# A change to a kernel

A Trainium2 kernel in raw Bass. Each change is traced through the code before it is run; then its result is given, and at the end why.

## The inputs

The reference program's inputs, by name, type and shape:

~~~text
x: float32 [8, 1024, 512]
ctx_1024: float32 [8, 1024, 512]
g_xattn: float32 [1]
g_ffn: float32 [1]
L0_xattn_w_q: float32 [512, 512]
L0_xattn_w_k: float32 [512, 512]
L0_xattn_w_v: float32 [512, 512]
L0_ffn_W1: float32 [2048, 512]
L0_ffn_b1: float32 [2048]
L0_ffn_W2: float32 [512, 2048]
L0_ffn_b2: float32 [512]
~~~

## The kernel

This version passes the check below. Parts that the changes do not touch are left out, as marked.

~~~python
from contextlib import ExitStack
import math
import concourse.bass as bass
from concourse import mybir
ALU = mybir.AluOpType
ACT = mybir.ActivationFunctionType
AX = mybir.AxisListType
F32 = mybir.dt.float32
F16 = mybir.dt.float16
I32 = mybir.dt.int32
RMAX = bass.bass_isa.ReduceOp.max
RADD = bass.bass_isa.ReduceOp.add
P = 128
HI, LO = 0, 1
PASSES = ((HI, HI), (LO, HI), (HI, LO))
def gated_block(nc, x, ctxT, g_xattn, g_ffn, wqT, wkT, wv, w1T, b1c, w2T, b2, out):
    B, _, DC, S = ctxT.shape
    N, D = x.shape
    FC = b1c.shape[1]
    NT = N // P
    TB = S // P
    BODY = 2 * TB
    TURNS = NT // BODY
    GT = 4
    NG = NT // GT
    EPS = 1e-5
    NEG = -3.0e38
    XN = 2.0 ** 10
    TOP = 2.0 ** 13
    T_DOWN = 2.0 ** -18
    V_DOWN = 2.0 ** -22
    P_UP = 2.0 ** 14
    G_TOP = 2.0 ** 14
    TINY = 2.0 ** -40
# ... lines 35 to 37 left out
    with es:
        def sb(name, shape, dt=F32):
            return es.enter_context(nc.sbuf_tensor(name, shape, dt))
        def ps(name, shape, dt=F32):
            return es.enter_context(nc.psum_tensor(name, shape, dt))
        def sem(name):
            return es.enter_context(nc.semaphore(name))
# ... lines 45 to 50 left out
        xnT = sb("xnT", [P, 2, 2, DC, 2 * P], F16)
        x_ring = sb("x_ring", [P, 8, D])
        xn32 = sb("xn32", [P, 2, D])
        xn_s = sb("xn_s", [P, 2, 2, D], F16)
# ... lines 55 to 60 left out
        WR = 3
        WCH = 1024
# ... lines 63 to 67 left out
        ident = sb("ident", [P, P], F16)
# ... lines 69 to 92 left out
        x2_in = raw[:, :].rearrange("p (t d) -> p t d", d=D)
        yT = ctx_s[:, 0, :, :, :].rearrange("p a c s -> p (a c s)") \
            .rearrange("p (g a c n) -> p g a c n", g=2, a=2, c=DC)
        v_old = v_s[:, 0, :, :, :].rearrange("p a t d -> p (a t d)")
        g_s = v_old[:, 0:4 * 2 * 512].rearrange("p (r a n) -> p r a n", r=4, a=2)
        y_out = v_old[:, 4096:8192].bitcast(F32).rearrange("p (t d) -> p t d", d=D)
        s_ps = ps("s_ps", [P, S])
        pT_ps = ps("pT_ps", [P, 2, S], F16)
        v_ps = ps("v_ps", [P, D])
        t_ps = ps("t_ps", [P, 2, 2 * P])
        o_ps = ps("o_ps", [P, D])
        xT_ps = ps("xT_ps", [P, 2, DC, P], F16)
        pT32 = pT_ps[:, :, :].rearrange("p a n -> p (a n)").bitcast(F32)
        a_ps = y_ps = [s_ps[:, 0:D], s_ps[:, D:2 * D], pT32[:, 0:D], pT32[:, D:2 * D]]
        h_ps = [v_ps[:, :], t_ps[:, :, :].rearrange("p a n -> p (a n)")]
        x_in = [sem(f"x_in{i}") for i in range(8)]
        ctx_in = sem("ctx_in")
        w_qk_in = [sem(f"w_qk_in{c}") for c in range(DC)]
        w_v_in, small_in = sem("w_v_in"), sem("small_in")
        consts = sem("consts")
        a_mm, amax, amax_all = sem("a_mm"), sem("amax"), sem("amax_all")
        wmax, wmax_all = sem("wmax"), sem("wmax_all")
        link = sem("link")
        wv_scaled, wv_hi, wv_split = sem("wv_scaled"), sem("wv_hi"), sem("wv_split")
        a_scaled, a_hi, a_split = sem("a_scaled"), sem("a_hi"), sem("a_split")
        tanh_done = sem("tanh_done")
        ctx_max, ctx_max_all, ctx_scaled = sem("ctx_max"), sem("ctx_max_all"), sem("ctx_scaled")
        ctx_hi, ctx_split = sem("ctx_hi"), sem("ctx_split")
        bn_done, aggr_done, ln_var, ln_rstd = sem("bn_done"), sem("aggr_done"), sem("ln_var"), sem("ln_rstd")
        xn_ready, xn_hi, xn_lo = sem("xn_ready"), sem("xn_hi"), sem("xn_lo")
        x_tr, xT_ready = sem("x_tr"), sem("xT_ready")
        t_mm, t_hi, t_split = sem("t_mm"), sem("t_hi"), sem("t_split")
        v_mm, v_hi, v_split = sem("v_mm"), sem("v_hi"), sem("v_split")
        s_mm, s_masked, s_max, s_bias = sem("s_mm"), sem("s_masked"), sem("s_max"), sem("s_bias")
        p_exp, p_hi, p_split = sem("p_exp"), sem("p_hi"), sem("p_split")
        p_tr, pT_ready = sem("p_tr"), sem("pT_ready")
        pv_mm, o_inv, o_scaled, o_done = sem("pv_mm"), sem("o_inv"), sem("o_scaled"), sem("o_done")
        x2_stored = [sem(f"x2_stored{i}") for i in range(4)]
        w_loaded = [sem(f"w_loaded{i}") for i in range(WR)]
        w_summed, w_total, w_total_all, w_thresh = sem("w_summed"), sem("w_total"), sem("w_total_all"), sem("w_thresh")
        w_negs, w_ternary = sem("w_negs"), sem("w_ternary")
        x2_loaded = [sem(f"x2_loaded{i}") for i in range(8)]
        x2_biased = sem("x2_biased")
        h_mm, g_act, g_hi, g_split = sem("h_mm"), sem("g_act"), sem("g_hi"), sem("g_split")
        y_mm, y_done = sem("y_mm"), sem("y_done")
        y_stored = [sem(f"y_stored{i}") for i in range(4)]
        (C_TANH0, C_TANH1, C_G0, C_G1, C_WMAX, C_BMAX, C_MA, C_PA, C_PW, C_PG, C_SA, C_SW, C_SG,
         C_EA, C_FW, C_FG, C_TH1, C_NTH1, C_TH2, C_NTH2, C_CM, C_CP, C_CR, C_ALLA) = range(24)
        def col(c, n=1):
            return sc[:, c:c + n]
        C_ALLW, C_AMAX = C_ALLA + 2, C_ALLA + 4
        PRODUCTS = {-5: (0, 1), -4: (2,), -3: (3,)}
        A_SLOT, C_SLOT = -3, -2
        ctx_batches = ctxT
        LN_LEAD, XT_LEAD, T_LEAD = 5, 4, 2
        FIRST_SLOT = -LN_LEAD
        W_PLAN = {NT - 15: "SSS", NT - 14: "SSS", NT - 13: "SSS", NT - 12: "SS", NT - 11: "TS", NT - 10: "TS",
                  NT - 9: "TS", NT - 8: "TS", NT - 7: "TS", NT - 6: "TT", NT - 5: "TT", NT - 4: "TT", NT - 3: "TT",
                  NT - 2: "TT", NT - 1: "T"}
        TOTAL_SLOTS = {NT - 12: 0, NT - 6: 1}
        FIRST_SPLITS = {-2: (0,), -1: (1, 2), 0: (3,)}
        CTX_SPLITS = {5: (0,), 6: (1, 2), 7: (3,)}
        def ctx_step(s):
            return s % TB
        W_CHUNKS = [(src, dst, k) for src, dst in ((w1T, w1_s), (w2T, w2_s)) for k in range(DC * FC * P // WCH)]
        NW = len(W_CHUNKS)
        W_STEPS = []
        for at, kinds in W_PLAN.items():
            for kind in kinds:
                W_STEPS.append((at, kind, sum(k == kind for _, k, _ in W_STEPS)))
        def w_turn(t, kind):
            return [(m, n) for m, (at, k, n) in enumerate(W_STEPS) if at == t and k == kind]
        def w_dst(n):
            _, dst, k = W_CHUNKS[n]
            return dst[:, :, :].rearrange("p a n -> p (a n)")[:, k * WCH:(k + 1) * WCH]
        LN_STEPS = (2, 4, 7, 10)
        XT_STEPS = (4, 6, 9, 12)
        block = es.enter_context(nc.Block())
        @block.sync
        def _(sp):
            def load_x(tile):
                sp.dma_start(x_ring[:, tile], x_tiles[tile]).then_inc(x_in[tile], 16)
            load_x(0)
            for c in range(DC):
                sp.dma_start(wqk_in[:, 0, c], wqT[:, c]).then_inc(w_qk_in[c], 16)
                sp.dma_start(wqk_in[:, 1, c], wkT[:, c]).then_inc(w_qk_in[c], 16)
                if c < 2:
                    load_x(c + 1)
            sp.dma_start(wv32, wv).then_inc(w_v_in, 16)
            sp.dma_start(raw[:, :], ctx_batches[0].rearrange("p c s -> p (c s)")).then_inc(ctx_in, 16)
            for t in range(3, 8):
                load_x(t)
            def load_ctx(batch):
                sp.wait_ge(ctx_split, 4 * batch)
                sp.dma_start(raw[:, :], ctx_batches[batch].rearrange("p c s -> p (c s)")).then_inc(ctx_in, 16)
            def load_weights(m):
                if m >= WR:
                    _, kind, n = W_STEPS[m - WR]
                    sp.wait_ge(w_summed if kind == "S" else w_ternary, n + 1)
                src, _, k = W_CHUNKS[W_STEPS[m][2]]
                sp.dma_start(w_in[:, m % WR], src[:, k * WCH:(k + 1) * WCH]).then_inc(w_loaded[m % WR], 16)
            def load_x2(tile, u):
                sp.dma_start(x2_in[:, u], out_tiles[tile]).then_inc(x2_loaded[u], 16)
            def slot(it, s, last=False):
                t = it * BODY + s
                if last:
                    for m, (at, _, _) in enumerate(W_STEPS):
                        if at == t:
                            load_weights(m)
                if not last or t + 7 < NT:
                    sp.wait_ge(o_done, t)
                    sp.dma_start(x_ring[:, (s + 7) % 8], x_tiles[t + 7]).then_inc(x_in[(s + 7) % 8], 16)
                sp.wait_ge(o_done, t)
                sp.dma_start(out_tiles[t - 1], x2_ring[:, (s - 1) % 4]).then_inc(x2_stored[(s - 1) % 4], 16)
                if s % TB == 7 and (not last or t + 9 < NT):
                    load_ctx(it * 2 + s // TB + 2)
            for i in range(4):
                sp.sem_inc(x2_stored[i], 16)
                sp.sem_inc(y_stored[i], 16)
            sp.sem_inc(y_done, GT)
            load_ctx(1)
            with sp.Fori(0, TURNS - 1) as it:
                for s in range(1, BODY + 1):
                    slot(it, s)
            for s in range(1, BODY + 1):
                slot(TURNS - 1, s, last=True)
                if s == BODY - 6:
                    sp.wait_ge(ctx_split, 4 * B)
                    for i in range(4):
                        sp.wait_ge(x2_stored[i], 2 * 16)
                        load_x2(i, i)
            for i in range(4):
                sp.wait_ge(x2_stored[i], 16 * (NT // 4 + 1))
            def group(it, gg, last=False):
                g = it * 2 + gg
                if not last or g + 1 < NG:
                    sp.wait_ge(y_done, (g + 1) * GT)
                    for i in range(GT):
                        load_x2(g * GT + GT + i, ((gg + 1) % 2) * GT + i)
                for i in range(GT):
                    sp.wait_ge(y_done, (g + 1) * GT + i + 1)
                    sp.dma_start(out_tiles[g * GT + i], y_out[:, i]).then_inc(y_stored[i], 16)
            with sp.Fori(0, NG // 2 - 1) as it:
                group(it, 0)
                group(it, 1)
            group(NG // 2 - 1, 0, last=True)
            group(NG // 2 - 1, 1, last=True)
            for i in range(4):
                sp.wait_ge(y_stored[i], 16 * (NG + 1))
        @block.gpsimd
        def _(pool):
            g = nc.gpsimd
            g.memset(ident[:, :], 0.0).then_inc(consts, 1)
            g.memset(causal[:, :], 0.0).then_inc(consts, 1)
            g.memset(minus_half[:, :], -0.5).then_inc(consts, 1)
            pool.wait_ge(consts, 3)
            g.affine_select(out=ident[:, :], in_=ident[:, :], compare_op=ALU.not_equal, fill=1.0, base=0,
                            pattern=[[-1, P]], channel_multiplier=1).then_inc(consts, 1)
            g.affine_select(out=causal[:, :], in_=causal[:, :], compare_op=ALU.is_ge, fill=NEG, base=0,
                            pattern=[[-1, P]], channel_multiplier=1).then_inc(consts, 1)
            pool.wait_ge(small_in, 64)
            def norm(it, s, ctx_batch=None):
                k = it * BODY + s + LN_LEAD
                r = (s + LN_LEAD) % 2
                pool.wait_ge(ln_var, k + 1)
                g.tensor_tensor(rstd[:, r:r + 1], var_s[:, r:r + 1], minus_half[:, :], ALU.pow).then_inc(ln_rstd, 1)
                pool.wait_ge(xn_hi, k + 1)
                if ctx_batch is not None:
                    pool.wait_ge(ctx_max, ctx_batch + 1)
                if s + LN_LEAD >= 2:
                    pool.wait_ge(x_tr, k - 1)
                g.tensor_tensor(xn_s[:, r, LO], xn32[:, r], xn_s[:, r, HI], ALU.subtract).then_inc(xn_lo, 1)
            def slot(it, s, last=False):
                t = it * BODY + s
                reduce_ctx = s > 0 and ctx_step(s) == 3 and (not last or t + TB < NT)
                if not last or t + LN_LEAD < NT + GT:
                    norm(it, s, it * 2 + s // TB + 1 if reduce_ctx else None)
                if last and t + LN_LEAD >= NT and t + LN_LEAD < NT + GT:
                    add_bias(t + LN_LEAD - NT, t + LN_LEAD - NT)
                if reduce_ctx:
                    g.partition_all_reduce(call[:, :], cmax[:, :], P, RMAX).then_inc(ctx_max_all, 1)
                if last and t in TOTAL_SLOTS:
                    w = TOTAL_SLOTS[t]
                    pool.wait_ge(w_total, w + 1)
                    g.partition_all_reduce(wtot[:, 2 + w:3 + w], wtot[:, w:w + 1], P, RADD).then_inc(w_total_all, 1)
            def add_bias(tile, u):
                pool.wait_ge(xn_ready, NT + tile + 1)
                g.tensor_tensor(x2_in[:, u], x2_in[:, u], b2_row[:, :], ALU.add).then_inc(x2_biased, 1)
            for s in range(FIRST_SLOT, 1):
                slot(0, s)
                if s == C_SLOT:
                    pool.wait_ge(ctx_max, 1)
                    g.partition_all_reduce(call[:, :], cmax[:, :], P, RMAX).then_inc(ctx_max_all, 1)
                if s == A_SLOT:
                    pool.wait_ge(wmax, 2)
                    g.partition_all_reduce(sc[:, C_ALLW:C_ALLW + 2], sc[:, C_WMAX:C_WMAX + 2], P,
                                           RMAX).then_inc(wmax_all, 1)
                    pool.wait_ge(amax, 1)
                    g.partition_all_reduce(sc[:, C_ALLA:C_ALLA + 2], sc[:, C_AMAX:C_AMAX + 2], P,
                                           RMAX).then_inc(amax_all, 1)
            with pool.Fori(0, TURNS - 1) as it:
                for s in range(1, BODY + 1):
                    slot(it, s)
            for s in range(1, BODY + 1):
                slot(TURNS - 1, s, last=True)
            def group(it, gg):
                for i in range(GT):
                    tile = it * 2 * GT + gg * GT + GT + i
                    r = i % 2
                    pool.wait_ge(ln_var, NT + tile + 1)
                    g.tensor_tensor(rstd[:, r:r + 1], var_s[:, r:r + 1], minus_half[:, :], ALU.pow).then_inc(ln_rstd, 1)
                    pool.wait_ge(xn_hi, NT + tile + 1)
                    pool.wait_ge(x_tr, NT + tile - 1)
                    g.tensor_tensor(xn_s[:, r, LO], xn32[:, r], xn_s[:, r, HI], ALU.subtract).then_inc(xn_lo, 1)
                    add_bias(tile, ((gg + 1) % 2) * GT + i)
            with pool.Fori(0, NG // 2 - 1) as it:
                group(it, 0)
                group(it, 1)
            group(NG // 2 - 1, 0)
        @block.scalar
        def _(act):
            a = nc.scalar
            act.dma_start(col(C_G0), g_xattn.partition_broadcast(P)).then_inc(small_in, 16)
            act.dma_start(col(C_G1), g_ffn.partition_broadcast(P)).then_inc(small_in, 16)
            act.dma_start(b1_s[:, :], b1c).then_inc(small_in, 16)
            act.dma_start(b2_row[:, :], b2.partition_broadcast(P)).then_inc(small_in, 16)
            act.wait_ge(small_in, 64)
            a.activation(col(C_TANH0, 2), col(C_G0, 2), ACT.Tanh).then_inc(tanh_done, 1)
            raw4 = raw[:, :].rearrange("p (c s) -> p c s", c=DC)
            def ctx_upper(batch, par, q):
                act.wait_ge(ctx_scaled, batch + 1)
                cols = slice(q * 2 * P, (q + 1) * 2 * P)
                a.activation(ctx_s[:, par, HI, :, cols], raw4[:, :, cols], ACT.Copy,
                             scale=csc[:, :]).then_inc(ctx_hi, 1)
            def softmax(it, s):
                t = it * BODY + s
                w = (s % TB + 1) * P
                r = s % 2
                act.wait_ge(s_bias, t + 1)
                act.wait_ge(p_split, t)
                a.activation(p32[:, 0:w], s_ps[:, 0:w], ACT.Exp, bias=ebias[:, r:r + 1],
                             scale=esc[:, (s // TB) % 2:(s // TB) % 2 + 1],
                             accum_out=rowsum[:, r:r + 1]).then_inc(p_exp, 1)
                act.wait_ge(p_exp, t + 1)
                act.wait_ge(p_tr, t)
                a.activation(p_s[:, HI, 0:w], p32[:, 0:w], ACT.Copy, scale=P_UP).then_inc(p_hi, 1)
            def sum_weight(m, n):
                act.wait_ge(w_loaded[m % WR], 16 * (m // WR + 1))
                a.activation(w_dst(n), w_in[:, m % WR], ACT.Abs, accum_out=wsum[:, n:n + 1]).then_inc(w_summed, 1)
            def slot(it, s, last=False):
                t = it * BODY + s
                if s >= 0 and (not last or t < NT):
                    softmax(it, s)
                if s >= -T_LEAD and (not last or t < NT - T_LEAD):
                    pr, h = ((s + T_LEAD) // 2) % 2, s % 2
                    act.wait_ge(t_mm, t + T_LEAD + 1)
                    a.activation(tT[:, pr, HI, 2 * h:2 * h + 2], t_ps[:, :, :], ACT.Copy,
                                 scale=T_DOWN).then_inc(t_hi, 1)
                if not last or t + LN_LEAD < NT + GT:
                    k = t + LN_LEAD
                    r = (s + LN_LEAD) % 2
                    act.wait_ge(xn_ready, k + 1)
                    if s + LN_LEAD >= 2:
                        act.wait_ge(x_tr, k - 1)
                    a.activation(xn_s[:, r, HI], xn32[:, r], ACT.Copy).then_inc(xn_hi, 1)
                if s > 0 and (not last or t + TB < NT):
                    for q in CTX_SPLITS.get(ctx_step(s), ()):
                        ctx_upper(it * 2 + s // TB + 1, (s // TB + 1) % 2, q)
                if s >= -1 and (not last or t + 1 < NT):
                    j, par = (s + 1) % TB, ((s + 1) // TB) % 2
                    act.wait_ge(v_mm, t + 2)
                    a.activation(v_s[:, par, HI, j], v_ps[:, :], ACT.Copy, scale=V_DOWN).then_inc(v_hi, 1)
                if s >= -XT_LEAD and (not last or t + XT_LEAD < NT + GT):
                    k = t + XT_LEAD
                    act.wait_ge(x_tr, k + 1)
                    if not last or k < NT:
                        pr, q = ((s + XT_LEAD) // 2) % 2, (s + XT_LEAD) % 2
                        dst = xnT[:, pr, :, :, q * P:(q + 1) * P]
                    else:
                        dst = yT[:, 0, :, :, (k - NT) * P:(k - NT + 1) * P]
                    a.activation(dst, xT_ps[:, :, :, :], ACT.Copy).then_inc(xT_ready, 1)
                for m, n in w_turn(t, "S") if last else ():
                    sum_weight(m, n)
            for s in range(FIRST_SLOT, 1):
                slot(0, s)
                if s == A_SLOT:
                    act.wait_ge(wv_scaled, 1)
                    a.activation(wv_s[:, HI], wv32, ACT.Copy, scale=col(C_SW)).then_inc(wv_hi, 1)
                    act.wait_ge(a_scaled, 1)
                    for m in range(DC):
                        a.activation(a_s[:, HI, m], a_ps[m], ACT.Copy, scale=col(C_SA)).then_inc(a_hi, 1)
                for q in FIRST_SPLITS.get(s, ()):
                    ctx_upper(0, 0, q)
            with act.Fori(0, TURNS - 1) as it:
                for s in range(1, BODY + 1):
                    slot(it, s)
            for s in range(1, BODY + 1):
                slot(TURNS - 1, s, last=True)
            def hidden(F, f):
                act.wait_ge(h_mm, F + 1)
                if f >= 2:
                    act.wait_ge(g_split, F - 1)
                a.activation(g32[:, f % 2], h_ps[f % 2], ACT.Gelu, bias=b1_s[:, f % FC:f % FC + 1],
                             scale=1.0 / XN).then_inc(g_act, 1)
                act.wait_ge(g_act, F + 1)
                a.activation(g_s[:, f % 4, HI], g32[:, f % 2], ACT.Copy, scale=col(C_SG)).then_inc(g_hi, 1)
            def group(it, gg, last=False):
                for f in range(FC):
                    F = it * 2 * FC + gg * FC + f
                    if not last or F + 2 < NG * FC:
                        hidden(F + 2, f + 2)
                    if f in LN_STEPS and (not last or F + FC < NG * FC):
                        i = LN_STEPS.index(f)
                        k = NT + GT + (it * 2 + gg) * GT + i
                        act.wait_ge(xn_ready, k + 1)
                        act.wait_ge(x_tr, k - 1)
                        a.activation(xn_s[:, i % 2, HI], xn32[:, i % 2], ACT.Copy).then_inc(xn_hi, 1)
                    if f in XT_STEPS and (not last or F + FC < NG * FC):
                        i = XT_STEPS.index(f)
                        k = NT + GT + (it * 2 + gg) * GT + i
                        act.wait_ge(x_tr, k + 1)
                        a.activation(yT[:, (gg + 1) % 2, :, :, i * P:(i + 1) * P], xT_ps[:, :, :, :],
                                     ACT.Copy).then_inc(xT_ready, 1)
            hidden(0, 0)
            hidden(1, 1)
            with act.Fori(0, NG // 2 - 1) as it:
                group(it, 0)
                group(it, 1)
            group(NG // 2 - 1, 0, last=True)
            group(NG // 2 - 1, 1, last=True)
        @block.vector
        def _(dve):
            v = nc.vector
            links = [0]
            def linked(ins):
                links[0] += 1
                ins.then_inc(link, 1)
                dve.wait_ge(link, links[0])
            def power_scale(mx, pw, scale, top):
                linked(v.tensor_scalar(mx, mx, TINY, None, ALU.max))
                linked(v.tensor_scalar(pw.bitcast(I32), mx.bitcast(I32), 0x7F800000, None, ALU.bitwise_and))
                linked(v.reciprocal(scale, pw))
                linked(v.tensor_scalar(scale, scale, top, None, ALU.mult))
            raw4 = raw[:, :].rearrange("p (c s) -> p c s", c=DC)
            def ctx_lower(batch, par, q):
                dve.wait_ge(ctx_hi, 4 * batch + q + 1)
                cols = slice(q * 2 * P, (q + 1) * 2 * P)
                v.scalar_tensor_tensor(out=ctx_s[:, par, LO, :, cols], in0=raw4[:, :, cols], scalar=csc[:, :],
                                       in1=ctx_s[:, par, HI, :, cols], op0=ALU.mult,
                                       op1=ALU.subtract).then_inc(ctx_split, 1)
            def scale_wv():
# ... lines 444 to 456 left out
            def wv_lower():
                dve.wait_ge(wv_hi, 1)
                v.scalar_tensor_tensor(out=wv_s[:, LO], in0=wv32, scalar=col(C_SW), in1=wv_s[:, HI],
                                       op0=ALU.mult, op1=ALU.subtract).then_inc(wv_split, 1)
            def ctx_half(h):
                return v.tensor_reduce(cmax[:, h:h + 1], raw[:, h * DC * S // 2:(h + 1) * DC * S // 2], AX.X, ALU.max,
                                       apply_absolute_value=True)
            def scale_first_ctx():
                dve.wait_ge(ctx_max_all, 1)
                linked(v.tensor_tensor(col(C_CM), call[:, 0:1], call[:, 1:2], ALU.max))
                power_scale(col(C_CM), col(C_CP), col(C_CR), TOP)
                v.tensor_copy(csc[:, :], col(C_CR)).then_inc(ctx_scaled, 1)
                dve.wait_ge(ctx_scaled, 1)
                linked(v.tensor_scalar(fsc[:, 0:1], col(C_FW), col(C_CP), None, ALU.mult))
                linked(v.tensor_scalar(esc[:, 0:1], col(C_EA), col(C_CP), None, ALU.mult))
# ... lines 472 to 485 left out
            def ln_variance(k, r):
                v.bn_aggr(mv[:, r], bn6[:, r]).then_inc(aggr_done, 1)
                dve.wait_ge(aggr_done, k + 1)
                v.tensor_scalar(var_s[:, r:r + 1], mv[:, r, 1:2], EPS, XN ** -2, ALU.add, ALU.mult).then_inc(ln_var, 1)
            def ln_rows(k, r, src, free):
                dve.wait_ge(ln_rstd, k + 1)
                if free:
                    dve.wait_ge(xn_lo, k - 1)
                v.tensor_scalar(xn32[:, r], src, mv[:, r, 0:1], rstd[:, r:r + 1], ALU.subtract,
                                ALU.mult).then_inc(xn_ready, 1)
            def ctx_scale(batch, par, nth):
                dve.wait_ge(ctx_max_all, batch + 1)
                def after(ins, n):
                    ins.then_inc(link, 1)
                    dve.wait_ge(link, nth * 4 + links[0] + n)
# ... lines 501 to 508 left out
                v.tensor_copy(col(C_CR), csc[:, :]).then_inc(ctx_scaled, 1)
            def slot(it, s, last=False):
                t = it * BODY + s
                live = s >= 0 and (not last or t < NT)
# ... lines 513 to 516 left out
                if norm:
                    if not last or k < NT:
                        src = x_ring[:, (s + LN_LEAD) % 8]
                        dve.wait_ge(x_in[(s + LN_LEAD) % 8], it * 2 * 16 + ((s + LN_LEAD) // 8 + 1) * 16)
                    else:
                        src = x2_in[:, k - NT]
# ... lines 523 to 551 left out
                if s >= -T_LEAD and (not last or t < NT - T_LEAD):
                    pr, h = ((s + T_LEAD) // 2) % 2, s % 2
                    dve.wait_ge(t_hi, t + T_LEAD + 1)
                    v.scalar_tensor_tensor(out=tT[:, pr, LO, 2 * h:2 * h + 2], in0=t_ps[:, :, :], scalar=T_DOWN,
                                           in1=tT[:, pr, HI, 2 * h:2 * h + 2], op0=ALU.mult,
# ... lines 557 to 561 left out
                if s >= 1:
# ... lines 563 to 569 left out
                    dve.wait_ge(pv_mm, t)
                    dve.wait_ge(x2_stored[(s - 1) % 4], it * (BODY // 4) * 16 + ((s - 1) // 4 + 1) * 16)
                    v.scalar_tensor_tensor(out=x2_ring[:, (s - 1) % 4], in0=o_ps[:, :], scalar=osc[:, q:q + 1],
                                           in1=x_ring[:, (s - 1) % 8], op0=ALU.mult, op1=ALU.add).then_inc(o_done, 1)
# ... lines 574 to 633 left out
            def hidden(F, f, bn_tile=None):
                if bn_tile is not None:
                    dve.wait_ge(bn_done, bn_tile + 1)
                dve.wait_ge(g_hi, F + 1)
                v.scalar_tensor_tensor(out=g_s[:, f % 4, LO], in0=g32[:, f % 2], scalar=col(C_SG),
                                       in1=g_s[:, f % 4, HI], op0=ALU.mult, op1=ALU.subtract).then_inc(g_split, 1)
            def group(it, gg, last=False):
                g = it * 2 + gg
                for f in range(FC):
                    F = g * FC + f
                    norm = f in LN_STEPS and (not last or F + FC < NG * FC)
                    if norm:
                        i = LN_STEPS.index(f)
                        u = ((gg + 1) % 2) * GT + i
                        k = NT + GT + g * GT + i
                        dve.wait_ge(x2_loaded[u], (it * 16 + 16) if gg == 0 else (it * 16 + 32))
                        v.bn_stats(bn6[:, i % 2], x2_in[:, u]).then_inc(bn_done, 1)
                    if not last or F + 2 < NG * FC:
                        hidden(F + 2, f + 2, k if norm else None)
                    if norm:
                        ln_variance(k, i % 2)
                        ln_rows(k, i % 2, x2_in[:, u], True)
                    if f == FC - 1:
                        for i in range(GT):
                            dve.wait_ge(y_mm, g * GT + i + 1)
                            dve.wait_ge(x2_biased, g * GT + i + 1)
                            dve.wait_ge(y_stored[i], (g + 1) * 16)
                            v.scalar_tensor_tensor(out=y_out[:, i], in0=y_ps[i], scalar=col(C_FG),
                                                   in1=x2_in[:, gg * GT + i], op0=ALU.mult,
                                                   op1=ALU.add).then_inc(y_done, 1)
            hidden(0, 0)
            hidden(1, 1)
            with dve.Fori(0, NG // 2 - 1) as it:
                group(it, 0)
                group(it, 1)
            group(NG // 2 - 1, 0, last=True)
            group(NG // 2 - 1, 1, last=True)
        @block.tensor
        def _(pe):
            mm = nc.tensor.matmul
            def product(c):
                pe.wait_ge(w_qk_in[c], 32)
                for m in range(DC):
                    last_mm = mm(a_ps[m], wqk_in[:, 0, c, m * P:(m + 1) * P], wqk_in[:, 1, c, :],
                                 start=(c == 0), stop=(c == DC - 1))
                    if c == DC - 1 and m % 2:
                        last_mm.then_inc(a_mm, 1)
            def transposes(k, r):
                pe.wait_ge(xn_lo, k + 1)
                if not isinstance(k, int) or k > 0:
                    pe.wait_ge(xT_ready, k)
                for a in (HI, LO):
                    for c in range(DC):
                        tr = nc.tensor.transpose(xT_ps[:, a, c], xn_s[:, r, a, c * P:(c + 1) * P], ident[:, :])
                tr.then_inc(x_tr, 1)
            def hidden(F, f, g):
                if f % FC == 0:
                    pe.wait_ge(xT_ready, NT + (g + 1) * GT)
                if f >= 2:
                    pe.wait_ge(g_act, F - 1)
                for a in (HI, LO):
                    for c in range(DC):
                        last_mm = mm(h_ps[f % 2], w1_s[:, c, (f % FC) * P:(f % FC + 1) * P],
                                     yT[:, (f // FC) % 2, a, c, :], start=(a == HI and c == 0),
                                     stop=(a == LO and c == DC - 1))
                last_mm.then_inc(h_mm, 1)
            def slot(it, s, last=False):
                t = it * BODY + s
                i = s % TB
                if s >= 1:
                    pe.wait_ge(p_split, t)
                    for a in (HI, LO):
                        for j in range((s - 1) % TB + 1):
                            tr = nc.tensor.transpose(pT_ps[:, a, j * P:(j + 1) * P], p_s[:, a, j * P:(j + 1) * P],
                                                     ident[:, :])
                    tr.then_inc(p_tr, 1)
                if s >= 0 and (not last or t < NT):
                    par, pr, q = (s // TB) % 2, (s // 2) % 2, s % 2
                    pe.wait_ge(t_split, t - q + 2)
                    pe.wait_ge(ctx_split, it * 8 + s // TB * 4 + i // 2 + 1)
                    if s >= 1:
                        pe.wait_ge(p_exp, t)
                    w = (i + 1) * P
                    for lo in range(0, w, 512):
                        hi = min(w, lo + 512)
                        for n, (ta, ca) in enumerate(PASSES):
                            for c in range(DC):
                                last_mm = mm(s_ps[:, lo:hi], tT[:, pr, ta, c, q * P:(q + 1) * P],
                                             ctx_s[:, par, ca, c, lo:hi], start=(n == 0 and c == 0),
                                             stop=(n == 2 and c == DC - 1))
                    last_mm.then_inc(s_mm, 1)
                if s >= -T_LEAD and (not last or t < NT - T_LEAD):
                    pr, h = ((s + T_LEAD) // 2) % 2, s % 2
                    pe.wait_ge(xT_ready, t + T_LEAD - h + 2)
                    if s == -T_LEAD:
                        pe.wait_ge(a_hi, DC)
                    else:
                        pe.wait_ge(t_split, t + T_LEAD)
                    for dd in range(2):
                        d = 2 * h + dd
                        for n, (xa, aa) in enumerate(PASSES):
                            if s == -T_LEAD and dd == 0 and aa == LO:
                                pe.wait_ge(a_split, DC)
                            for c in range(DC):
                                last_mm = mm(t_ps[:, dd], a_s[:, aa, c, d * P:(d + 1) * P], xnT[:, pr, xa, c, :],
                                             start=(n == 0 and c == 0), stop=(n == 2 and c == DC - 1))
                    last_mm.then_inc(t_mm, 1)
                if last and t == NT:
                    pe.wait_ge(w_ternary, NW)
                    hidden(0, 0, 0)
                    hidden(1, 1, 0)
                if s >= 1:
                    pe.wait_ge(pT_ready, t)
                    pe.wait_ge(v_split, t + 1 if not last or t < NT else NT)
                    if last and t == NT:
                        pe.wait_ge(o_done, NT - 1)
                    jn, par = (s - 1) % TB, ((s - 1) // TB) % 2
                    for n, (pa, va) in enumerate(PASSES):
# ... lines 752 to 755 left out
                if s >= -1 and (not last or t + 1 < NT):
                    j, par = (s + 1) % TB, ((s + 1) // TB) % 2
                    pe.wait_ge(ctx_split, it * 8 + (s + 1) // TB * 4 + j // 2 + 1)
                    if s >= 0:
                        pe.wait_ge(v_split, t + 1)
                    else:
                        pe.wait_ge(wv_split, 1)
                    for n, (ca, va) in enumerate(PASSES):
                        for c in range(DC):
                            last_mm = mm(v_ps[:, :], ctx_s[:, par, ca, c, j * P:(j + 1) * P], wv_s[:, va, c, :],
                                         start=(n == 0 and c == 0), stop=(n == 2 and c == DC - 1))
                    last_mm.then_inc(v_mm, 1)
                if s >= -XT_LEAD and (not last or t + XT_LEAD < NT + GT):
                    transposes(t + XT_LEAD, (s + XT_LEAD) % 2)
            for s in range(FIRST_SLOT, 1):
                slot(0, s)
                for c in PRODUCTS.get(s, ()):
                    product(c)
                if s == FIRST_SLOT:
                    pe.wait_ge(consts, 5)
            with pe.Fori(0, TURNS - 1) as it:
                for s in range(1, BODY + 1):
                    slot(it, s)
            for s in range(1, BODY + 1):
                slot(TURNS - 1, s, last=True)
            def group(it, gg, last=False):
                g = it * 2 + gg
                for f in range(FC):
                    F = g * FC + f
                    if not last or F + 2 < NG * FC:
                        hidden(F + 2, gg * FC + f + 2, g + (f + 2) // FC)
                    pe.wait_ge(g_split, F + 1)
                    for i in range(GT):
                        if f == 0:
                            pe.wait_ge(y_done, g * GT + i + 1)
                        for a in (HI, LO):
                            last_mm = mm(y_ps[i], g_s[:, f % 4, a, i * P:(i + 1) * P], w2_s[:, f, :],
                                         start=(f == 0 and a == HI), stop=(f == FC - 1 and a == LO))
                        if f == FC - 1:
                            last_mm.then_inc(y_mm, 1)
                    if f in XT_STEPS and (not last or F + FC < NG * FC):
                        i = XT_STEPS.index(f)
                        transposes(NT + GT + g * GT + i, i % 2)
            with pe.Fori(0, NG // 2 - 1) as it:
                group(it, 0)
                group(it, 1)
            group(NG // 2 - 1, 0, last=True)
            group(NG // 2 - 1, 1, last=True)
def kernel(x, ctx_1024, g_xattn, g_ffn, L0_xattn_w_q, L0_xattn_w_k, L0_xattn_w_v, L0_ffn_W1, L0_ffn_b1,
           L0_ffn_W2, L0_ffn_b2):
    import numpy as np
    import concourse.bacc as bacc
    from concourse.bass_utils import run_bass_kernel_spmd
    B, S, D = x.shape
    C = D // P
    def chunks(a):
        return np.ascontiguousarray(a.reshape(a.shape[0] // P, P, -1).transpose(1, 0, 2))
    arrays = {
        "x": np.ascontiguousarray(np.asarray(x).reshape(B * S, D)),
# ... lines 815 to 824 left out
    }
    nc = bacc.Bacc("TRN2", target_bir_lowering=False, num_devices=1)
    args = {n: nc.dram_tensor(f"in_{n}", a.shape, mybir.dt.from_np(a.dtype), kind="ExternalInput").ap()
            for n, a in arrays.items()}
    out = nc.dram_tensor("out_y", (B * S, D), F32, kind="ExternalOutput").ap()
# ... lines 830 to 833 left out
~~~

## The check

Each version is built for the chip and then run in the instruction-level simulator with its race detector on. The run must end, and the outputs must be finite and agree with the reference within bounds. A version can fail by a data race, a semaphore race, a deadlock, NaN or inf, wrong values, a read of memory that it has not written, or a refusal by the build. The simulator fills memory that was never written with NaN and refuses most reads of bytes that still belong to an earlier tile. The race detector takes semaphore waits and drains, with what follows from them, as order. Queue order serves between TensorE's matmuls and transposes, except in the row-tile case below; on another engine it does not order a compute instruction's write after an earlier compute instruction's read, whatever the distance. It also counts as data races, when nothing orders them, two engines on one PSUM bank and 32-partition quadrant, reads included; two matmuls from different row tiles of one tiling mode into one bank and quadrant; and two Pool instructions in which different Q7 cores both read or both write the same 16 partitions, the cores being counted from each operand's start partition. A wait on an engine's compute instruction covers its earlier compute instructions. Most reads of SBUF or PSUM bytes last written under another tensor's name are refused, padding included.

## Change 1, to the kernel above

~~~diff
--- before.py
+++ after.py
@@ -101,7 +101,6 @@
         v_ps = ps("v_ps", [P, D])
         t_ps = ps("t_ps", [P, 2, 2 * P])
         o_ps = ps("o_ps", [P, D])
-        xT_ps = ps("xT_ps", [P, 2, DC, P], F16)
         pT32 = pT_ps[:, :, :].rearrange("p a n -> p (a n)").bitcast(F32)
         a_ps = y_ps = [s_ps[:, 0:D], s_ps[:, D:2 * D], pT32[:, 0:D], pT32[:, D:2 * D]]
         h_ps = [v_ps[:, :], t_ps[:, :, :].rearrange("p a n -> p (a n)")]
@@ -120,7 +119,8 @@
         ctx_hi, ctx_split = sem("ctx_hi"), sem("ctx_split")
         bn_done, aggr_done, ln_var, ln_rstd = sem("bn_done"), sem("aggr_done"), sem("ln_var"), sem("ln_rstd")
         xn_ready, xn_hi, xn_lo = sem("xn_ready"), sem("xn_hi"), sem("xn_lo")
-        x_tr, xT_ready = sem("x_tr"), sem("xT_ready")
+        x_turned = [sem(f"x_turned{i}") for i in range(2)]
+        turn_issued, turn_free = sem("turn_issued"), sem("turn_free")
         t_mm, t_hi, t_split = sem("t_mm"), sem("t_hi"), sem("t_split")
         v_mm, v_hi, v_split = sem("v_mm"), sem("v_hi"), sem("v_split")
         s_mm, s_masked, s_max, s_bias = sem("s_mm"), sem("s_masked"), sem("s_max"), sem("s_bias")
@@ -165,8 +165,9 @@
         def w_dst(n):
             _, dst, k = W_CHUNKS[n]
             return dst[:, :, :].rearrange("p a n -> p (a n)")[:, k * WCH:(k + 1) * WCH]
+        def turned_before(it, s):
+            return it * BODY * 16 + 16 * ((s + LN_LEAD) - (s + LN_LEAD) % 2)
         LN_STEPS = (2, 4, 7, 10)
-        XT_STEPS = (4, 6, 9, 12)
         block = es.enter_context(nc.Block())
         @block.sync
         def _(sp):
@@ -193,8 +194,26 @@
                 sp.dma_start(w_in[:, m % WR], src[:, k * WCH:(k + 1) * WCH]).then_inc(w_loaded[m % WR], 16)
             def load_x2(tile, u):
                 sp.dma_start(x2_in[:, u], out_tiles[tile]).then_inc(x2_loaded[u], 16)
+            def turn(k, r, dst):
+                sp.wait_ge(xn_lo, k + 1)
+                sp.sem_inc(turn_issued, 1)
+                for a in (HI, LO):
+                    sp.dma_start_transpose(dst[:, a], xn_s[:, r, a]).then_inc(x_turned[r], 16)
+            def turn_row(it, s, last=False):
+                t = it * BODY + s
+                k = t + XT_LEAD
+                if last and k >= NT:
+                    turn(k, s % 2, yT[:, 0, :, :, (k - NT) * P:(k - NT + 1) * P])
+                    return
+                if s + XT_LEAD >= 4:
+                    sp.wait_ge(t_mm, k - 2)
+                    sp.sem_inc(turn_free, 1)
+                pr, q = ((s + XT_LEAD) // 2) % 2, (s + XT_LEAD) % 2
+                turn(k, s % 2, xnT[:, pr, :, :, q * P:(q + 1) * P])
             def slot(it, s, last=False):
                 t = it * BODY + s
+                if not last or t + XT_LEAD < NT + GT:
+                    turn_row(it, s, last)
                 if last:
                     for m, (at, _, _) in enumerate(W_STEPS):
                         if at == t:
@@ -210,6 +229,8 @@
                 sp.sem_inc(x2_stored[i], 16)
                 sp.sem_inc(y_stored[i], 16)
             sp.sem_inc(y_done, GT)
+            for s in range(-XT_LEAD, 1):
+                turn_row(0, s)
             load_ctx(1)
             with sp.Fori(0, TURNS - 1) as it:
                 for s in range(1, BODY + 1):
@@ -229,6 +250,10 @@
                     sp.wait_ge(y_done, (g + 1) * GT)
                     for i in range(GT):
                         load_x2(g * GT + GT + i, ((gg + 1) % 2) * GT + i)
+                    sp.wait_ge(h_mm, g * FC + FC)
+                    sp.sem_inc(turn_free, 1)
+                    for i in range(GT):
+                        turn(NT + GT + g * GT + i, i % 2, yT[:, (gg + 1) % 2, :, :, i * P:(i + 1) * P])
                 for i in range(GT):
                     sp.wait_ge(y_done, (g + 1) * GT + i + 1)
                     sp.dma_start(out_tiles[g * GT + i], y_out[:, i]).then_inc(y_stored[i], 16)
@@ -260,7 +285,7 @@
                 if ctx_batch is not None:
                     pool.wait_ge(ctx_max, ctx_batch + 1)
                 if s + LN_LEAD >= 2:
-                    pool.wait_ge(x_tr, k - 1)
+                    pool.wait_ge(x_turned[r], turned_before(it, s))
                 g.tensor_tensor(xn_s[:, r, LO], xn32[:, r], xn_s[:, r, HI], ALU.subtract).then_inc(xn_lo, 1)
             def slot(it, s, last=False):
                 t = it * BODY + s
@@ -302,7 +327,7 @@
                     pool.wait_ge(ln_var, NT + tile + 1)
                     g.tensor_tensor(rstd[:, r:r + 1], var_s[:, r:r + 1], minus_half[:, :], ALU.pow).then_inc(ln_rstd, 1)
                     pool.wait_ge(xn_hi, NT + tile + 1)
-                    pool.wait_ge(x_tr, NT + tile - 1)
+                    pool.wait_ge(x_turned[r], 16 * (NT + tile - i % 2))
                     g.tensor_tensor(xn_s[:, r, LO], xn32[:, r], xn_s[:, r, HI], ALU.subtract).then_inc(xn_lo, 1)
                     add_bias(tile, ((gg + 1) % 2) * GT + i)
             with pool.Fori(0, NG // 2 - 1) as it:
@@ -353,7 +378,7 @@
                     r = (s + LN_LEAD) % 2
                     act.wait_ge(xn_ready, k + 1)
                     if s + LN_LEAD >= 2:
-                        act.wait_ge(x_tr, k - 1)
+                        act.wait_ge(x_turned[r], turned_before(it, s))
                     a.activation(xn_s[:, r, HI], xn32[:, r], ACT.Copy).then_inc(xn_hi, 1)
                 if s > 0 and (not last or t + TB < NT):
                     for q in CTX_SPLITS.get(ctx_step(s), ()):
@@ -362,15 +387,6 @@
                     j, par = (s + 1) % TB, ((s + 1) // TB) % 2
                     act.wait_ge(v_mm, t + 2)
                     a.activation(v_s[:, par, HI, j], v_ps[:, :], ACT.Copy, scale=V_DOWN).then_inc(v_hi, 1)
-                if s >= -XT_LEAD and (not last or t + XT_LEAD < NT + GT):
-                    k = t + XT_LEAD
-                    act.wait_ge(x_tr, k + 1)
-                    if not last or k < NT:
-                        pr, q = ((s + XT_LEAD) // 2) % 2, (s + XT_LEAD) % 2
-                        dst = xnT[:, pr, :, :, q * P:(q + 1) * P]
-                    else:
-                        dst = yT[:, 0, :, :, (k - NT) * P:(k - NT + 1) * P]
-                    a.activation(dst, xT_ps[:, :, :, :], ACT.Copy).then_inc(xT_ready, 1)
                 for m, n in w_turn(t, "S") if last else ():
                     sum_weight(m, n)
             for s in range(FIRST_SLOT, 1):
@@ -405,14 +421,8 @@
                         i = LN_STEPS.index(f)
                         k = NT + GT + (it * 2 + gg) * GT + i
                         act.wait_ge(xn_ready, k + 1)
-                        act.wait_ge(x_tr, k - 1)
+                        act.wait_ge(x_turned[i % 2], 16 * (k - i % 2))
                         a.activation(xn_s[:, i % 2, HI], xn32[:, i % 2], ACT.Copy).then_inc(xn_hi, 1)
-                    if f in XT_STEPS and (not last or F + FC < NG * FC):
-                        i = XT_STEPS.index(f)
-                        k = NT + GT + (it * 2 + gg) * GT + i
-                        act.wait_ge(x_tr, k + 1)
-                        a.activation(yT[:, (gg + 1) % 2, :, :, i * P:(i + 1) * P], xT_ps[:, :, :, :],
-                                     ACT.Copy).then_inc(xT_ready, 1)
             hidden(0, 0)
             hidden(1, 1)
             with act.Fori(0, NG // 2 - 1) as it:
@@ -678,17 +688,10 @@
                                  start=(c == 0), stop=(c == DC - 1))
                     if c == DC - 1 and m % 2:
                         last_mm.then_inc(a_mm, 1)
-            def transposes(k, r):
-                pe.wait_ge(xn_lo, k + 1)
-                if not isinstance(k, int) or k > 0:
-                    pe.wait_ge(xT_ready, k)
-                for a in (HI, LO):
-                    for c in range(DC):
-                        tr = nc.tensor.transpose(xT_ps[:, a, c], xn_s[:, r, a, c * P:(c + 1) * P], ident[:, :])
-                tr.then_inc(x_tr, 1)
             def hidden(F, f, g):
                 if f % FC == 0:
-                    pe.wait_ge(xT_ready, NT + (g + 1) * GT)
+                    for r in range(2):
+                        pe.wait_ge(x_turned[r], 16 * (NT + (g + 1) * GT))
                 if f >= 2:
                     pe.wait_ge(g_act, F - 1)
                 for a in (HI, LO):
@@ -724,7 +727,8 @@
                     last_mm.then_inc(s_mm, 1)
                 if s >= -T_LEAD and (not last or t < NT - T_LEAD):
                     pr, h = ((s + T_LEAD) // 2) % 2, s % 2
-                    pe.wait_ge(xT_ready, t + T_LEAD - h + 2)
+                    for r in range(2):
+                        pe.wait_ge(x_turned[r], it * BODY * 16 + (s + T_LEAD - h + 2) * 16)
                     if s == -T_LEAD:
                         pe.wait_ge(a_hi, DC)
                     else:
@@ -765,8 +769,6 @@
                             last_mm = mm(v_ps[:, :], ctx_s[:, par, ca, c, j * P:(j + 1) * P], wv_s[:, va, c, :],
                                          start=(n == 0 and c == 0), stop=(n == 2 and c == DC - 1))
                     last_mm.then_inc(v_mm, 1)
-                if s >= -XT_LEAD and (not last or t + XT_LEAD < NT + GT):
-                    transposes(t + XT_LEAD, (s + XT_LEAD) % 2)
             for s in range(FIRST_SLOT, 1):
                 slot(0, s)
                 for c in PRODUCTS.get(s, ()):
@@ -793,9 +795,6 @@
                                          start=(f == 0 and a == HI), stop=(f == FC - 1 and a == LO))
                         if f == FC - 1:
                             last_mm.then_inc(y_mm, 1)
-                    if f in XT_STEPS and (not last or F + FC < NG * FC):
-                        i = XT_STEPS.index(f)
-                        transposes(NT + GT + g * GT + i, i % 2)
             with pe.Fori(0, NG // 2 - 1) as it:
                 group(it, 0)
                 group(it, 1)
~~~

### Trace

1. Hunks in diff order.
 - PSUM: `xT_ps` is removed.
 - Semaphores: `x_tr` and `xT_ready` go; `x_turned[0..1]`, `turn_issued` and `turn_free` arrive.
 - Helper: `turned_before` arrives and `XT_STEPS` goes.
 - SP: `turn`, `turn_row`, a call at the head of each `slot`, five calls before `load_ctx(1)`, and four turns inside `group` behind `h_mm`. These write `xnT` and `yT` and read `xn_s`.
 - Pool: waits on `x_tr` become waits on `x_turned`, in `norm` and `group`.
 - ACT: the same replacement for `xn_hi`; the copies from `xT_ps` go.
 - PE: `transposes` and its calls go; the waits in `hidden` and before `t_mm` change to `x_turned`.

2. Operands of the transfer. `sp.dma_start_transpose(dst[:, a], xn_s[:, r, a])` takes F16 from 128 partitions, [128, 512], and writes [128, DC, 128] in SBUF. The Trainium skill's DMA page asks for HWDGE issue, a 2-byte dtype, a partition count that is a multiple of 16, an SBUF destination and 32-byte alignment. SP issues it, the dtype is F16, and the column offsets are multiples of 128 elements (256 bytes). Whether the builder takes a three-dimensional destination cannot be settled from the printed lines. All transposes are on SP, so there is a single transposing stream. The bytes of `xn_s` come from ACT (HI) and Pool (LO). `xn_lo >= k + 1` covers LO directly, and HI through Pool's own `xn_hi` wait.

3. Count on `x_turned[r]`. Each turn posts two increments of 16, so 32 per tile of parity r. XT_LEAD = 4 makes `s % 2` the parity of k.
 - `turned_before(0, -3)`: k = 2, 16*2 = 32, tile 0. For k = 3: 16*(3 - 1) = 32, tile 1. For k = 20: 320 = ten even tiles, 0 to 18.
 - PE: s = -2 waits 32 on both (tiles 0, 1); s = -1, h = 1, gives 32; s = 0 gives 64 (tiles 0 to 3). At t = NT - 3 the value is 16*NT.
 Could increments of two turns mix to meet one wait? Tile k+2 is turned after `xn_lo >= k + 3`, and Pool posts that only after its wait for the full count of tile k. HI and LO of one turn share the semaphore, but every wait is at a multiple of 32. No mix is possible.

4. Overwriting `xnT`. Tile k reuses the pair of tiles k-4. For k = 4 the readers are the `t_mm` steps s = -2 and -1, counts 1 and 2; `sp.wait_ge(t_mm, k - 2)` waits 2. For k = 5 it waits 3, more than needed. Count 3 comes from PE slot 0, which needs tiles 0 to 3, turned already. Ordered, without a cycle.

5. SP order in the main phase. Slot t first turns tile t+4. That needs `xn_lo` from Pool slot t-1 and `t_mm >= t + 2` from PE slot t-1. PE slot t-1 needs tiles up to t+2 at most, turned in SP slot t-2. SP slot t-2 ends on `o_done >= t - 2` from DVE slot t-2, and sometimes on `load_ctx`, whose `ctx_split` belongs to the same slot number. Pool and ACT in slot t' need tile t'+3, from SP slot t'-1. Every dependence points to an earlier slot or to an earlier point, on the printed lines. Before the loop, `load_ctx(1)` now stands behind the turn of tile 4, which needs `t_mm >= 2`; PE slot -1 uses only batch 0. This phase moves on.

6. `yT` over `ctx_s[:, 0]`. The first such turn is at t = NT - 4. SP has waited `o_done >= NT - 5`, which follows `pv_mm` of PE slot NT - 5. PE's last reads of parity 0 (batch B-2) lie in slots up to NT - 9, earlier on PE. The write is ordered, and it is under the same tensor name.

7. The removed PE work carried waits on `xn_lo` and `xT_ready`, and ACT's copies carried `x_tr`. The readers of `xnT` and `yT` are PE's `t_mm` and `hidden`, and both now wait on `x_turned`. Hidden lines of DVE's `slot` are left out, so nothing is claimed about them.

8. The feed-forward phase. Before: PE called `transposes` at f = 4, 6, 9, 12 of the same group, interleaved with `hidden`. Now SP in `group` does
 `sp.wait_ge(h_mm, g * FC + FC)`
 and only then turns the four tiles of the next group. Does anything that leads to that `h_mm` need one of these turns?
 `hidden(F)` on PE posts count F+1, so count (g+1)*FC requires F = (g+1)*FC - 1, the last hidden step of group g.

9. Value of FC. In the passing code, steps 10 (`LN_STEPS`) and 12 (`XT_STEPS`) must occur, or `xT_ready` would never reach NT + (g+1)*GT. So FC >= 13.

10. ACT in group g = 0. At step f it first runs `hidden(F + 2, f + 2)`, then, at f in (2, 4, 7, 10), the next tile's `xn_hi`.
 - f = 2, i = 0: k = NT+4, waits `x_turned[0] >= 16*(NT+4)`: even tiles up to NT+2, turned in the main phase. Met.
 - f = 4, i = 1: 16*(NT+5-1), odd tiles up to NT+3. Met.
 - f = 7, i = 2: ACT has done hidden 0 to 9, so `g_act` = 10. Then k = NT+6 and the wait is `act.wait_ge(x_turned[0], 16 * (k - 0))` = 16*(NT+6), one turn more: tile NT+4.
 Tile NT+4 is the first turn in SP's `group(0, 0)`, behind `h_mm >= FC`.

11. PE meanwhile. `hidden(F)` waits `g_act >= F - 1`. With `g_act` held at 10, F = 11 can run and F = 12 waits for 11. So `h_mm` stops at 12 at most. SP needs FC >= 13.
 The ring is ACT at f = 7 → SP's turn of NT+4 → `h_mm >= FC` → PE `hidden(12)` → `g_act >= 11` → ACT's `hidden(10)` at f = 8, behind the blocked wait. No other line increments `x_turned[0]`, `h_mm` or `g_act`. Pool is held on the same turn at i = 2, as a bystander. No schedule gets out, since every link is a semaphore value or in-order program flow.

12. Correction check of step 10: could the main phase have already turned tile NT+4? `turn_row` runs only for `t + XT_LEAD < NT + GT`, so k ends at NT+3. The ring stands.

13. Weighing. The main phase's counts, overwrites and SP order hold on the printed lines. The transpose form is a smaller uncertainty at build. The certain fault is the circular wait in the first feed-forward group: SP demands all FC hidden steps before the first of the next group's turns, while ACT needs that turn after ten of them. The forecast is a deadlock, with ACT, PE, SP and Pool all waiting.

Verdict before the run: it deadlocks (chance of passing: 3 in 100).

### Result

The version deadlocked.

~~~text
DeadlockException: Deadlock detected!
simulate(): machine quiescent with 39 timeline(s) still parked — deadlock:
  core 0 I-1205: parked on SemWait { wait: SyncWait { sync_type: semaphore, id: 139, ant_name: Some("xn_hi"), wait_mode: sem_ge_reg, wait_value: None, wait_reg: Some("Pool_tmp_1199") }, receive_overhead_ns: 8 }
  core 0 I-1970: parked on SemWait { wait: SyncWait { sync_type: semaphore, id: 141, ant_name: Some("x_turned0"), wait_mode: sem_ge_reg, wait_value: None, wait_reg: Some("Activation_tmp_1967") }, receive_overhead_ns: 8 }
  core 0 I-3791: parked on SemWait { wait: SyncWait { sync_type: semaphore, id: 188, ant_name: Some("g_hi"), wait_mode: sem_ge_reg, wait_value: None, wait_reg: Some("DVE_tmp_3788") }, receive_overhead_ns: 7 }
  core 0 I-687: parked on SemWait { wait: SyncWait { sync_type: semaphore, id: 186, ant_name: Some("h_mm"), wait_mode: sem_ge_reg, wait_value: None, wait_reg: Some("SP_tmp_684") }, receive_overhead_ns: 0 }
  core 0 I-7287: parked on SemWait { wait: SyncWait { sync_type: semaphore, id: 187, ant_name: Some("g_act"), wait_mode: sem_ge_reg, wait_value: None, wait_reg: Some("PE_tmp_7284") }, receive_overhead_ns: 29 }
[cut]
~~~

## Trying a fix

Step 11 names this ring: ACT is parked on `x_turned0`, SP on `h_mm`, PE on `g_act` in the cut message; Pool waits for ACT's `xn_hi`. The overwritten half of `yT` needs only the previous group's hidden steps finished, so the `h_mm` count must shrink.

~~~diff
--- before.py
+++ after.py
@@ -251,5 +251,5 @@
                     for i in range(GT):
                         load_x2(g * GT + GT + i, ((gg + 1) % 2) * GT + i)
-                    sp.wait_ge(h_mm, g * FC + FC)
+                    sp.wait_ge(h_mm, g * FC + 1)
                     sp.sem_inc(turn_free, 1)
                     for i in range(GT):
~~~

Count `g * FC + 1` follows the last read of the `yT` half by group g - 1, and PE posts it before any turn of group g + 1 is needed. SP can then turn each tile as `xn_lo` arrives, ahead of ACT's step 7. The deadlock hid the rest of the run, so a data race or wrong values from the transposing transfers may still show; the printed waits order them, so a pass is likely. Chance of passing: 82 in 100.

The patched version passed the check.

The pass confirms that the smaller `h_mm` count cures the ring and bears out the transposes' order and values in the simulator; the patched version was not run on a chip. No overlap or part of the change is given up. The forecast's "each tile" is false. In group 0, tiles NT+4 and NT+5 can be turned ahead of ACT's wait at step 7, and only NT+4 must be. Tiles NT+6 and NT+7 get their `xn_hi` at steps 7 and 10, behind ACT's waits. The cause's "needs only the previous group's hidden steps" fails at g = 0, where `ctx_s` readers come first, held by `o_done`. For g > 0 the count g * FC already covers the last read of that half; the patch asks for one step more, which PE can run without the new turns.

## Why change 1 failed

The deciding rule comes from the code: each wait needs an increment that stands behind another blocked wait. The passing kernel had no such gate: PE transposed tile NT+4 at f = 4, between its own hidden steps, so the turn never waited for the rest of them. A chip would hang too: the Trainium skill's page on debugging hangs names unsatisfiable semaphore waits as a cause.

The trace in hindsight. The forecast was right. Steps 10 and 11 decided it: `g_act` stops at 10, `h_mm` at 12, and FC is at least 13. Recounted, the waits 16*(NT+4) are met by the main phase and 16*(NT+6) is not.

Step 11's "Pool is held on the same turn at i = 2" holds only through ACT. Pool is parked on `xn_hi >= NT + 7`, which ACT has yet to post; its own `x_turned` wait stands after that line and was not reached.

Step 2's doubt over the three-dimensional transpose destination is settled for the build, since the program was simulated, and the patched version's outputs agree with the reference. Steps 3 to 6 are consistent with the patched version, which keeps those lines. Step 7 left DVE's hidden lines open, and the verdict did not rest on them.

To carry over. When work interleaved with a loop's steps moves to another queue behind a count of those steps, check how many steps can run before something in the loop needs that work. The gate must cover the last reader of the buffer it guards, and must ask for no more steps than can run without the gated work.
